# A change to a kernel

A Trainium2 kernel in raw Bass. Each change is traced through the code before it is run; then its result is given, and at the end why.

## The inputs

The reference program's inputs, by name, type and shape:

~~~text
x: float32 [8, 100, 128]
ctx_1024: float32 [8, 1444, 128]
ctxb_2048x8: float32 [8, 1444, 8]
mask_1x1xSxS2_bk0: bool [1, 1, 100, 1444]
g_xattn: float32 [2]
g_ffn: float32 [2]
L0_xattn_Wq: float32 [128, 128]
L0_xattn_bq: float32 [128]
L0_xattn_Wk: float32 [128, 128]
L0_xattn_bk: float32 [128]
L0_xattn_Wv: float32 [128, 128]
L0_xattn_bv: float32 [128]
L0_xattn_Wo: float32 [128, 128]
L0_xattn_bo: float32 [128]
L0_ffn_gate_weight: float32 [64, 128]
L0_ffn_e_bias: float32 [64]
L0_ffn_w1: float32 [64, 64, 128]
L0_ffn_w2: float32 [64, 128, 64]
L0_ffn_w3: float32 [64, 64, 128]
L0_ffn_shared_gate: float32 [128, 128]
L0_ffn_shared_up: float32 [128, 128]
L0_ffn_shared_down: float32 [128, 128]
L1_xattn_Wq: float32 [128, 128]
L1_xattn_bq: float32 [128]
L1_xattn_Wk: float32 [128, 128]
L1_xattn_bk: float32 [128]
L1_xattn_Wv: float32 [128, 128]
L1_xattn_bv: float32 [128]
L1_xattn_Wo: float32 [128, 128]
L1_xattn_bo: float32 [128]
L1_ffn_router_w: float32 [8, 128]
L1_ffn_gate_w: float32 [8, 352, 128]
L1_ffn_up_w: float32 [8, 352, 128]
L1_ffn_down_w: float32 [8, 128, 352]
~~~

## The kernel

This version passes the check below. Parts that the changes do not touch are left out, as marked.

~~~python
from contextlib import ExitStack
import concourse.bass as bass
from concourse import mybir
F32 = mybir.dt.float32
F32R = mybir.dt.float32r
BF16 = mybir.dt.bfloat16
U8 = mybir.dt.uint8
ALU = mybir.AluOpType
ACT = mybir.ActivationFunctionType
AX = mybir.AxisListType.X
B, S, D = 8, 100, 128
NK = 1444
KEY_TILE = 121
KEY_TILES = -(-NK // KEY_TILE)
LAST_ROWS = NK - (KEY_TILES - 1) * KEY_TILE
NKP = KEY_TILES * KEY_TILE
H, DH, G, J = 16, 8, 4, 4
HQ = H * S
GQ = J * S
CHUNKS = [(0, 482), (482, 482), (964, 480)]
V_CHUNKS = 3
V_PER = KEY_TILES // V_CHUNKS
SCALE = float(DH) ** -0.5
BIG = 1e30
EPS = 1e-5
TOK = B * S
HALF = TOK // 2
HB = B // 2
E0, F0 = 64, 64
NG, PER_G, TOP_G, TOP_E = 8, 8, 4, 8
CAP = 128.0
ROUTE_SCALE = 2.5
UNITS0 = E0 // 2 + 1
E1, I1 = 8, 352
UNITS1 = E1 * I1 // 128
STRETCHES = [128 // F0, 16]
SPREADS = [2, 1]
RING = 4
MAX_W = 482
MAX_STARTS = [0, MAX_W, NK - MAX_W]
MAX_PAIR, MAX_THIRD, MAX_CHUNK = range(3)
MAX_QUADS = [[q for j in range(J) for q in ((MAX_PAIR, j, 0), (MAX_PAIR, j, 2), (MAX_THIRD, j, 2))],
             [(MAX_CHUNK, j, c) for j in range(J) for c in range(3)]]
QUADS = len(MAX_QUADS[0])
QUADS_AHEAD = 2
ROW_SLOT = QUADS - QUADS_AHEAD
TURN_OUT_SLOT, TURN_BACK_SLOT, OUT_SLOT, K_SLOT, V_SLOT = 1, 2, 3, 4, 7
FIRST_K_AFTER, FIRST_K_TAKEN = [1, 3, 5], [2, 4, 6]
TAIL, OUT_TAKEN = 2, 2
MASK_ROWS = 31
PARTS = {"a": (0, 6), "b": (6, 8)}
TURN_SLOT, LOGITS_SLOT = 4, 6
def rows_of(t):
    return KEY_TILE if t < KEY_TILES - 1 else LAST_ROWS
def landed(n, slot, ring, each):
    return n * (each // ring) + (each - slot * (each // ring))
CONSTS_EARLY = ["wk0", "bk0", "wv0", "ident", "wq0", "bq0", "head4_mask", "first"]
CONSTS_LATE = ["head_mask", "bv0", "gates", "wo0", "bo0", "before", "tie_mask", "wr0", "ebias",
               "wk1", "bk1", "wv1", "wq1", "bq1", "bv1", "wo1", "bo1", "wr1"]
PE_STEPS = ["xnT0_0", "xnT0_1", "any_b", "q0_0", "q0_1",
            "xnT1a_0", "xnT1a_1", "logits0a", "xnT1b", "logits0b", "ranks", "wT0", "moe_sum0", "y0_0", "y0_1", "xnT2_0", "xnT2_1", "q1_0", "q1_1",
            "xnT3a_0", "xnT3a_1", "logits1a", "xnT3b", "logits1b", "wT1", "moe_sum1", "y1_0", "y1_1"]
ACT_STEPS = ["root0", "xnT0_0", "xnT0_1", "tanh", "energy_exp",
             "root1a", "xnT1a_0", "xnT1a_1", "router0a", "root1b", "xnT1b", "router0b", "wT0", "yT0",
             "root2", "xnT2_0", "xnT2_1",
             "root3a", "xnT3a_0", "xnT3a_1", "root3b", "xnT3b", "router1", "wT1", "yT1"]
PE_MARK = {name: i + 1 for i, name in enumerate(PE_STEPS)}
ACT_MARK = {name: i + 1 for i, name in enumerate(ACT_STEPS)}
def flamingo(nc, a, out, scratch):
    with ExitStack() as ctx:
        def sb(name, shape, dt=F32):
            return ctx.enter_context(nc.sbuf_tensor(name, shape, dt))
        def sem(name):
            return ctx.enter_context(nc.semaphore(name))
        ident = sb("ident", [128, 128])
# ... lines 76 to 78 left out
        first = sb("first", [128, S])
        before = sb("before", [100, S])
# ... lines 81 to 83 left out
        zero_b = sb("zero_b", [128, 512], BF16)
# ... lines 85 to 98 left out
        xres = sb("xres", [100, B, D])
# ... lines 100 to 154 left out
        wb = [sb(f"wb{i}", [128, TOK]) for i in range(RING)]
# ... lines 156 to 158 left out
        x_hi, x_lo = over(qsel, 0, [128, TOK], F32R), over(qsel, TOK, [128, TOK], F32R)
        h_hi = [over(qsel, 2 * TOK + v * HALF, [128, HALF], F32R) for v in range(2)]
        h_lo = [over(qsel, 3 * TOK + v * HALF, [128, HALF], F32R) for v in range(2)]
        w_hi = [over(qst[k // 2], k % 2 * 768, [128, 3, 128], F32R) for k in range(RING)]
        w_lo = [over(qst[k // 2], k % 2 * 768 + 384, [128, 3, 128], F32R) for k in range(RING)]
        yT = over(vaug[0], 0, [128, TOK])
        rt = [over(ctxT[0], 0, [100, B * E0]), over(ctxT[0], B * E0, [100, B * E0])]
        rsc = over(ctxT[1], 0, [100, B * E0])
        rw = over(ctxT[1], B * E0, [100, B * E0])
# ... lines 168 to 173 left out
        wT = over(vaug[1], 0, [64, TOK])
        ps = ctx.enter_context(nc.psum_tensor("ps", [128, 2, 512], F32))
        pm = ctx.enter_context(nc.psum_tensor("pm", [128, 4, 512], F32))
        po = ctx.enter_context(nc.psum_tensor("po", [128, 512], F32))
        pc = ctx.enter_context(nc.psum_tensor("pc", [128, 512], F32))
# ... lines 179 to 193 left out
        dve_done = sem("dve_done")
        act_done = sem("act_done")
        pe_done = sem("pe_done")
        pool_init = sem("pool_init")
        A = [dict((n, sem(f"{n}{l}")) for n in (
# ... lines 199 to 205 left out
        M = [dict((n, sem(f"m{n}{l}")) for n in (
# ... lines 207 to 210 left out
            M[l]["wb_in"] = [sem(f"wb_in{l}_{i}") for i in range(RING)]
        out_done = sem("out_done")
        block = ctx.enter_context(nc.Block())
        marks = {}
# ... lines 215 to 217 left out
            def step(ins, name=None):
                n[0] += 1
                ins.then_inc(dve_done, 1)
                dve.wait_ge(dve_done, n[0])
                if name:
                    marks[name] = n[0]
# ... lines 224 to 246 left out
            def first_k_low(l):
                for c, (lo, w) in enumerate(CHUNKS):
                    dve.wait_ge(A[l]["khi_ready"], c + 1)
                    nc.vector.scalar_tensor_tensor(klo[0][:, lo:lo + w], first_k_bank[c][:, 0:w], bk[l][:, 0:1],
                                                   khi[0][:, lo:lo + w], ALU.add, ALU.subtract)\
                        .then_inc(A[l]["klo_ready"], 1)
# ... lines 253 to 260 left out
            def mask_fill():
                several([nc.vector.tensor_scalar(negq[:], mask_u[:], 1.0, any_two[:, 0:1], ALU.subtract, ALU.mult),
                         nc.vector.tensor_copy(ident_b[:], ident[:])])
# ... lines 264 to 291 left out
                def k_low(b, c):
                    lo, w = CHUNKS[c]
                    dve.wait_ge(s["khi_ready"], b * 3 + (c + 1))
                    nc.vector.scalar_tensor_tensor(klo[b % 2][:, lo:lo + w], pc[:, 0:w], bk[l][:, 0:1],
                                                   khi[b % 2][:, lo:lo + w], ALU.add, ALU.subtract)\
                        .then_inc(s["klo_ready"], 1)
# ... lines 298 to 330 left out
                def take_back(b):
                    dve.wait_ge(s["tail_ready"], 3 * b + 2)
                    nc.vector.tensor_copy(onormT[:], pc[:, 0:S]).then_inc(s["onormT_ready"], 1)
                def add_out(b):
                    dve.wait_ge(s["tail_ready"], 3 * b + 3)
                    nc.vector.tensor_tensor(xres[:, b, :], pc[0:S, 0:D], xres[:, b, :], ALU.add)\
                        .then_inc(s["tail_step"], 1)
# ... lines 338 to 383 left out
            def weights_low(l, u, slot):
                dve.wait_ge(M[l]["w_high"], u + 1)
                nc.vector.tensor_tensor(w_lo[slot], wts[slot][:], w_hi[slot], ALU.subtract).then_inc(M[l]["w_low"], 1)
            def experts(l):
                m = M[l]
                def hidden_low(u, v):
                    dve.wait_ge(m["h_high"], u * 2 + (v + 1))
                    nc.vector.tensor_tensor(h_lo[v], hw[v], h_hi[v], ALU.subtract).then_inc(m["h_low"], 1)
                def prod(u, v):
                    dve.wait_ge(m["silu_done"], u * 2 + (v + 1))
                    dve.wait_ge(m["up_ready"], u * 2 + (v + 1))
                    if not (isinstance(u, int) and u == 0):
                        dve.wait_ge(m["weighted"], u * 2 + (v - 1))
                    nc.vector.tensor_tensor(tu[v], pm[:, 2 + v, 0:HALF], sg[v], ALU.mult)\
                        .then_inc(m["prod_done"], 1)
                units = (UNITS0, UNITS1)[l]
                def unit(u, slot):
                    for v in range(2):
                        if not (isinstance(u, int) and u == 0):
                            hidden_low(u - 1, v)
                        prod(u, v)
                    if not (isinstance(u, int) and u + 2 >= units):
                        weights_low(l, u + 2, (slot + 2) % RING)
                unit(0, 0)
                unit(1, 1)
                for i in range((units - 4) // RING):
                    for k in range(RING):
                        unit(i * RING + (k + 2), (k + 2) % RING)
                for u in range((units - 4) // RING * RING + 2, units):
                    unit(u, u % RING)
                for v in range(2):
                    hidden_low(units - 1, v)
                for v in range(2):
                    dve.wait_ge(pe_done, PE_MARK[f"y{l}_{v}"])
                    xh = xres[:, v * HB:(v + 1) * HB, :]
                    step(nc.vector.scalar_tensor_tensor(
                        xh, ps[0:S, v, :].rearrange("p (b d) -> p b d", d=D), tgates[0:S, 2 + l:3 + l], xh,
                        ALU.mult, ALU.add), f"moe_out{l}_{v}")
            def split_tokens(l, part):
                b0, b1 = PARTS[part]
                cols = slice(b0 * S, b1 * S)
                dve.wait_ge(act_done, ACT_MARK[f"xnT{2 * l + 1}{part}" + ("_1" if part == "a" else "")])
                step(nc.vector.tensor_copy(x_hi[:, cols], xnT[:, cols]))
                step(nc.vector.tensor_tensor(x_lo[:, cols], xnT[:, cols], x_hi[:, cols], ALU.subtract), f"tokens{l}{part}")
# ... lines 428 to 510 left out
        def _(pool):
# ... lines 512 to 517 left out
            def attention(l):
# ... lines 519 to 552 left out
                def prep(b, par):
                    score_queries(b, par)
                    if b + 1 < B:
                        max_queries(b + 1)
                    for c in range(V_CHUNKS):
                        values(b, c, par)
                if l == 1:
                    pool.wait_ge(pe_done, PE_MARK["y0_1"])
                    for i in range(2):
                        nc.gpsimd.memset(vaug[i][:], 1.0).then_inc(pool_init, 1)
                    pool.wait_ge(pool_init, 10)
                pool.wait_ge(consts_early, len(CONSTS_EARLY) * 16)
                pool.wait_ge(dve_done, marks[f"qhi{l}"])
                max_queries(0)
                max_queries(1)
                if l == 0:
                    pool.wait_ge(consts_late, len(CONSTS_LATE) * 16)
                else:
                    pool.wait_ge(dve_done, marks["gate_ready"])
                for c in range(V_CHUNKS):
                    values(0, c, 0)
                pool.wait_ge(s["qsel_in"], 3 * G * 16)
                score_queries(0, 0)
                if l == 0:
                    pool.wait_ge(mask_in, 48)
                    pool.wait_ge(dve_done, marks["any_b"])
                    nc.gpsimd.tensor_scalar(negT[:], maskT_u[:], 1.0, BIG, ALU.subtract, ALU.mult).then_inc(pool_init, 1)
                    pool.wait_ge(pool_init, 7)
                    nc.gpsimd.tensor_tensor(negT[:], negT[:], any_b[0:KEY_TILE, :].unsqueeze(1)
                                            .broadcast_to([KEY_TILE, KEY_TILES, S]), ALU.mult).then_inc(pool_init, 1)
                prep(1, 1)
                for i in range((B - 2) // 2):
                    for k in range(2):
                        prep(i * 2 + (2 + k), k)
            def experts(l):
                m = M[l]
                def weigh(u, slot):
                    pool.wait_ge(m["wb_in"][slot], landed(u, slot, RING, 16 * SPREADS[l]))
                    for v in range(2):
                        pool.wait_ge(m["prod_done"], u * 2 + (v + 1))
                        if not (isinstance(u, int) and u == 0):
                            pool.wait_ge(m["h_low"], u * 2 + (v - 1))
                        nc.gpsimd.tensor_tensor(hw[v], tu[v], wb[slot][:, v * HALF:(v + 1) * HALF],
                                                ALU.mult).then_inc(m["weighted"], 1)
                units = (UNITS0, UNITS1)[l]
                weigh(0, 0)
                for i in range((units - 1) // RING):
                    for k in range(RING):
                        weigh(i * RING + (k + 1), (k + 1) % RING)
                for u in range((units - 1) // RING * RING + 1, units):
                    weigh(u, u % RING)
# ... lines 604 to 608 left out
        def _(act):
            n = [0]
            def step(ins, name):
                n[0] += 1
                ins.then_inc(act_done, 1)
                assert ACT_MARK[name] == n[0], (name, n[0])
            def root_all(p):
                act.wait_ge(dve_done, marks[f"var{p}"])
                step(nc.scalar.activation(rstd[:], var[:], ACT.Sqrt), f"root{p}")
            def transposed(p):
                for v in range(2):
                    act.wait_ge(pe_done, PE_MARK[f"xnT{p}_{v}"])
                    step(nc.scalar.copy(xnT[:, v * HALF:(v + 1) * HALF].rearrange("p (b q) -> p b q", q=S),
                                        ps[:, v, :].rearrange("p (b q) -> p b q", q=128)[:, :, 0:S]), f"xnT{p}_{v}")
            def part_turned(p, v):
                act.wait_ge(pe_done, PE_MARK[f"xnT{p}a_{v}"])
                b0, b1 = v * HB, min((v + 1) * HB, PARTS["a"][1])
                step(nc.scalar.copy(xnT[:, b0 * S:b1 * S].rearrange("p (b q) -> p b q", q=S),
                                    pm[:, v, 0:(b1 - b0) * 128].rearrange("p (b q) -> p b q", q=128)[:, :, 0:S]),
                     f"xnT{p}a_{v}")
            def root(p, part):
                b0, b1 = PARTS[part]
                act.wait_ge(dve_done, marks[f"var{p}{part}"])
                step(nc.scalar.activation(rstd[:, b0:b1], var[:, b0:b1], ACT.Sqrt), f"root{p}{part}")
# ... lines 633 to 641 left out
            def router0(part):
                b0, b1 = PARTS[part]
                act.wait_ge(pe_done, PE_MARK[f"logits0{part}"])
                step(nc.scalar.activation(rsc[:, b0 * E0:b1 * E0], logits_of[part][0:S, 0:(b1 - b0) * E0], ACT.Exp,
                                          scale=-1.0), f"router0{part}")
            def attention(l):
# ... lines 648 to 663 left out
                def max_row(b):
                    act.wait_ge(s["maxrow_ready"], b + 1)
                    if b >= 1:
                        act.wait_ge(s["mrow_in"][(b - 1) % 2], landed(b - 1, (b - 1) % 2, 2, 16))
                    nc.scalar.activation(mrow[:], pc[0:H, 0:S], ACT.Identity, scale=-1.0).then_inc(s["mrow_ready"], 1)
                def v_raw(b, c):
                    act.wait_ge(s["vproj_done"], b * 3 + (c + 1))
                    act.wait_ge(s["v_written"], (b * 3 + c - 1) * (1, 2)[l])
                    nc.scalar.copy(vraw[(c + b) % 2][:].rearrange("p t n -> p (t n)"), pc[0:KEY_TILE, :])\
                        .then_inc(s["vraw_ready"], 1)
                def outputs(b):
                    act.wait_ge(s["pv_done"], b * KEY_TILES + KEY_TILES)
                    if b >= 1:
                        act.wait_ge(s["onorm_ready"], b)
                    nc.scalar.copy(oraw[:], po[:, 0:GQ]).then_inc(s["oraw_ready"], 1)
# ... lines 679 to 709 left out
                outputs(B - 1)
            def weights_high(l, u, slot):
                m = M[l]
                act.wait_ge(m["w_in"][slot], landed(u, slot, RING, 16))
                if not (isinstance(u, int) and u < RING):
                    act.wait_ge(m["down_done"], u * 2 - (2 * RING - 2))
                nc.scalar.copy(w_hi[slot], wts[slot][:]).then_inc(m["w_high"], 1)
            def silu(l, u, v):
                m = M[l]
                act.wait_ge(m["gate_ready"], u * 2 + (v + 1))
                if not (isinstance(u, int) and u == 0):
                    act.wait_ge(m["prod_done"], u * 2 + (v - 1))
                nc.scalar.activation(sg[v], ps[:, v, 0:HALF], ACT.Silu).then_inc(m["silu_done"], 1)
            def experts(l):
                m = M[l]
                def hidden_high(u, v):
                    act.wait_ge(m["weighted"], u * 2 + (v + 1))
                    if not (isinstance(u, int) and u == 0):
                        act.wait_ge(m["down_done"], u * 2 + (v - 1))
                    nc.scalar.copy(h_hi[v], hw[v]).then_inc(m["h_high"], 1)
                units = (UNITS0, UNITS1)[l]
                def unit(u, slot):
                    for v in range(2):
                        if not (isinstance(u, int) and u == 0):
                            hidden_high(u - 1, v)
                        if not (isinstance(u, int) and u == 0):
                            silu(l, u, v)
                    if not (isinstance(u, int) and u + 2 >= units):
                        weights_high(l, u + 2, (slot + 2) % RING)
                unit(0, 0)
                unit(1, 1)
                for i in range((units - 4) // RING):
                    for k in range(RING):
                        unit(i * RING + (k + 2), (k + 2) % RING)
                for u in range((units - 4) // RING * RING + 2, units):
                    unit(u, u % RING)
                for v in range(2):
                    hidden_high(units - 1, v)
                act.wait_ge(pe_done, PE_MARK[f"moe_sum{l}"])
                step(nc.scalar.copy(yT.rearrange("p (v n) -> p v n", v=2), pm[:, 0:2, 0:HALF]), f"yT{l}")
            def first_k(l):
                for c, (lo, w) in enumerate(CHUNKS):
                    act.wait_ge(A[l]["kproj_done"], c + 1)
                    nc.scalar.activation(khi[0][:, lo:lo + w], first_k_bank[c][:, 0:w], ACT.Identity, bias=bk[l][:, 0:1])\
                        .then_inc(A[l]["khi_ready"], 1)
            def first_v(l):
# ... lines 756 to 762 left out
            root_all(0)
            act.wait_ge(consts_early, len(CONSTS_EARLY) * 16)
            first_k(0)
            transposed(0)
# ... lines 767 to 773 left out
            for i in range(2):
                nc.scalar.copy(qst[i][96:128, :].rearrange("p (h q) -> p h q", q=S),
                               first[96:128, :].unsqueeze(1).broadcast_to([32, H, S])).then_inc(first_ready, 1)
            act.wait_ge(consts_late, len(CONSTS_LATE) * 16)
            step(nc.scalar.activation(tgates[:], gates[:], ACT.Tanh), "tanh")
            first_v(0)
            attention(0)
            rest_turned(1)
            router0("b")
            silu(0, 0, 0)
            silu(0, 0, 1)
            act.wait_ge(pe_done, PE_MARK["wT0"])
            step(nc.scalar.copy(wT.rearrange("p (v b q) -> p v b q", v=2, q=S),
                                pm[0:E0, 0:2, :].rearrange("p v (b q) -> p v b q", q=128)[:, :, :, 0:S]), "wT0")
            experts(0)
            first_k(1)
            root_all(2)
            transposed(2)
            first_v(1)
            attention(1)
            rest_turned(3)
            act.wait_ge(dve_done, marks["logits_sub"])
            step(nc.scalar.activation(rt[0][:, 64:128], rt[0][:, 0:64], ACT.Exp), "router1")
            silu(1, 0, 0)
            silu(1, 0, 1)
            act.wait_ge(pe_done, PE_MARK["wT1"])
            step(nc.scalar.copy(wT[0:E1, :].rearrange("p (v b q) -> p v b q", v=2, q=S),
                                pm[0:E1, 0:2, :].rearrange("p v (b q) -> p v b q", q=128)[:, :, :, 0:S]), "wT1")
            experts(1)
        @block.tensor
        def _(pe):
            n = [0]
            def step(ins, name):
                n[0] += 1
                ins.then_inc(pe_done, 1)
                assert PE_MARK[name] == n[0], (name, n[0])
            def transpose_tokens(p):
                for v in range(2):
                    pe.wait_ge(dve_done, marks[f"xn{p}_{v}"])
                    for b in range(HB):
                        mm = nc.tensor.transpose(ps[:, v, b * 128:b * 128 + S], xn[:, v * HB + b, :], ident[0:S, 0:S])
                    step(mm, f"xnT{p}_{v}")
            def queries(l):
                for v in range(2):
                    pe.wait_ge(act_done, ACT_MARK[f"xnT{2 * l}_{v}"])
                    step(nc.tensor.matmul(ps[:, v, 0:HALF], wq[l][:], xnT[:, v * HALF:(v + 1) * HALF],
                                          start=True, stop=True), f"q{l}_{v}")
            def first_k(l):
                s = A[l]
                pe.wait_ge(s["ctx_in"][0], 16)
                for c, (lo, w) in enumerate(CHUNKS):
                    nc.tensor.matmul(first_k_bank[c][:, 0:w], wk[l][:], ctxT[0][:, lo:lo + w], start=True,
                                     stop=True).then_inc(s["kproj_done"], 1)
            def first_v(l):
                s = A[l]
                for c in range(V_CHUNKS):
                    for i in range(V_PER):
                        t = c * V_PER + i
                        mm = nc.tensor.matmul(first_v_bank[c][0:KEY_TILE, i * 128:(i + 1) * 128],
                                              ctxT[0][:, t * KEY_TILE:(t + 1) * KEY_TILE], wv[l][:],
                                              start=True, stop=True)
                    mm.then_inc(s["vproj_done"], 1)
            def turn(p, part):
                b0, b1 = PARTS[part]
                for lo in range(b0, b1, HB):
                    v = (lo - b0) // HB
                    pe.wait_ge(dve_done, marks[f"xn{p}{part}_{v}"])
                    for b in range(lo, min(lo + HB, b1)):
                        dst = pm[:, v, :] if part == "a" else ps[:, 0, :]
                        mm = nc.tensor.transpose(dst[:, (b - lo) * 128:(b - lo) * 128 + S], xn[:, b, :], ident[0:S, 0:S])
                    step(mm, f"xnT{p}{part}" + (f"_{v}" if part == "a" else ""))
            def logits(l, part):
                w, e = ((wr0, E0), (wr1, E1))[l]
                b0, b1 = PARTS[part]
                pe.wait_ge(act_done, ACT_MARK[f"xnT{2 * l + 1}{part}" + ("_1" if part == "a" else "")])
                for b in range(b0, b1):
                    dst, i = (logits_of[part], b - b0) if l == 0 else (logits_at, b)
                    mm = nc.tensor.matmul(dst[0:S, i * e:(i + 1) * e], xnT[:, b * S:(b + 1) * S], w[:],
                                          start=True, stop=True)
                step(mm, f"logits{l}{part}")
# ... lines 854 to 929 left out
                def weigh(b, t):
                    r = rows_of(t)
                    pe.wait_ge(s["probs_ready"], (b * KEY_TILES + t) * G + G)
                    if t == 0:
                        pe.wait_ge(s["v_written"], (b * 3 + 3) * (1, 2)[l])
                        if b >= 1:
                            pe.wait_ge(s["oraw_ready"], b)
                    for g in range(G):
                        for j in range(J):
                            h = J * g + j
                            mm = nc.tensor.matmul(po[32 * j:32 * j + 32, g * S:(g + 1) * S],
                                                  vaug[b % 2][0:r, t, 9 * h:9 * h + 32],
                                                  probs[t % 2][0:r, h * S:(h + 1) * S],
                                                  start=(t == 0 and g == 0), stop=(t == KEY_TILES - 1),
                                                  tile_position=(0, 32 * j), skip_group_check=True)
                    mm.then_inc(s["pv_done"], 1)
# ... lines 946 to 954 left out
                def turn_back(b):
                    pe.wait_ge(s["onorm_ready"], b + 1)
                    nc.tensor.transpose(pc[:, 0:S], onorm[:], ident[0:S, 0:S]).then_inc(s["tail_ready"], 1)
                def project(b):
                    pe.wait_ge(s["onormT_ready"], b + 1)
                    nc.tensor.matmul(pc[0:S, 0:D], onormT[:], wo[l][:], start=True, stop=True)\
                        .then_inc(s["tail_ready"], 1)
# ... lines 962 to 1007 left out
                turn_out(B - 1)
                turn_back(B - 1)
                project(B - 1)
            def experts(l, opening=False):
                m = M[l]
                units = (UNITS0, UNITS1)[l]
                def product(dst, hi, lo, x_high, x_low, alone):
                    for k, (w, x) in enumerate(((hi, x_high), (lo, x_high), (hi, x_low))):
                        mm = nc.tensor.matmul(dst, w, x, start=(alone and k == 0), stop=(alone and k == 2),
                                              skip_group_check=not alone)
                    return mm
                def gate_up(u, slot):
                    pe.wait_ge(m["w_low"], u + 1)
                    for v in range(2):
                        cols = slice(v * HALF, (v + 1) * HALF)
                        if not (isinstance(u, int) and u == 0):
                            pe.wait_ge(m["prod_done"], u * 2 + (v - 1))
                        product(ps[:, v, 0:HALF], w_hi[slot][:, 0, :], w_lo[slot][:, 0, :], x_hi[:, cols], x_lo[:, cols],
                                True).then_inc(m["gate_ready"], 1)
                        product(pm[:, 2 + v, 0:HALF], w_hi[slot][:, 1, :], w_lo[slot][:, 1, :], x_hi[:, cols],
                                x_lo[:, cols], True).then_inc(m["up_ready"], 1)
                def down(u, slot):
                    for v in range(2):
                        pe.wait_ge(m["h_low"], u * 2 + (v + 1))
                        product(pm[:, v, 0:HALF], w_hi[slot][:, 2, :], w_lo[slot][:, 2, :], h_hi[v], h_lo[v],
                                False).then_inc(m["down_done"], 1)
                if opening:
                    pe.wait_ge(dve_done, marks[f"tokens{l}b"])
                    gate_up(0, 0)
                    return
                pe.wait_ge(act_done, ACT_MARK[f"wT{l}"])
                for v in range(2):
                    nc.tensor.matmul(pm[:, v, 0:HALF], zero_b[:, 0:128], zero_b[:, 0:HALF], start=True, stop=False,
                                     skip_group_check=True)
                for i in range((units - 1) // RING):
                    for k in range(RING):
                        gate_up(i * RING + (k + 1), (k + 1) % RING)
                        down(i * RING + k, k)
                for u in range((units - 1) // RING * RING, units):
                    if u + 1 < units:
                        gate_up(u + 1, (u + 1) % RING)
                    down(u, u % RING)
                for v in range(2):
                    mm = nc.tensor.matmul(pm[:, v, 0:HALF], zero_b[:, 0:128], zero_b[:, 0:HALF], start=False, stop=True,
                                          skip_group_check=True)
                step(mm, f"moe_sum{l}")
                pe.wait_ge(act_done, ACT_MARK[f"yT{l}"])
                for v in range(2):
                    for b in range(HB):
                        mm = nc.tensor.transpose(ps[0:S, v, b * D:(b + 1) * D], yT[:, (v * HB + b) * S:(v * HB + b + 1) * S],
                                                 ident[:])
                    step(mm, f"y{l}_{v}")
            def weights_across(l, e):
                pe.wait_ge(dve_done, marks[f"weights{l}"])
                w3 = rw[:, 0:B * e].rearrange("p (b e) -> p b e", e=e)
                for b in range(B):
                    mm = nc.tensor.transpose(pm[0:e, b // HB, (b % HB) * 128:(b % HB) * 128 + S], w3[:, b, :],
                                             ident[0:S, 0:S])
                step(mm, f"wT{l}")
            pe.wait_ge(consts_early, len(CONSTS_EARLY) * 16)
            pe.wait_ge(pool_init, 3)
            first_k(0)
            transpose_tokens(0)
            pe.wait_ge(dve_done, marks["any_diag"])
            pe.wait_ge(A[0]["klo_ready"], 3)
            step(nc.tensor.matmul(pc[:, 0:S], ones_f[0:S, :], any_diag[:], start=True, stop=True), "any_b")
            queries(0)
            first_v(0)
            pe.wait_ge(dve_done, marks["any_b"])
            pe.wait_ge(pool_init, 6)
            pe.wait_ge(consts_late, len(CONSTS_LATE) * 16)
            attention(0)
            turn(1, "b")
            logits(0, "b")
            experts(0, opening=True)
            pe.wait_ge(dve_done, marks["chosenb"])
            for b in range(B):
                for c in range(b + 1):
                    mm = nc.tensor.matmul(pc[0:S, b * E0:(b + 1) * E0], (before_b[:] if c == b else ones_b[0:S, 0:S]),
                                          rsel_b[:, c, :], start=(c == 0), stop=(c == b))
            step(mm, "ranks")
            weights_across(0, E0)
            experts(0)
            first_k(1)
            transpose_tokens(2)
            queries(1)
            first_v(1)
            attention(1)
            turn(3, "b")
            logits(1, "b")
            experts(1, opening=True)
            weights_across(1, E1)
            experts(1)
        @block.sync
        def _(sp):
            sp.dma_start(xres[:], a["x"].rearrange("b q d -> q b d")).then_inc(x_in, 16)
            def context(l, b, par):
                s = A[l]
                if not (isinstance(b, int) and b < 2):
                    sp.wait_ge(s["vproj_done"], b * 3 - 3)
                sp.dma_start(ctxT[par][:, 0:NK], a["ctxT"][bass.ds(b, 1)].rearrange("a p n -> p (a n)"))\
                    .then_inc(s["ctx_in"][par], 16)
# ... lines 1110 to 1118 left out
            def row(l, b):
                sp.wait_ge(A[l]["mrow_ready"], b + 1)
                if l == 0 and b == 0:
                    sp.wait_ge(first_ready, 2)
                sp.dma_start(qst[b % 2][96:97, :].bitcast(F32),
                             mrow[:].bitcast(F32)).then_inc(A[l]["mrow_in"][b % 2], 16)
# ... lines 1125 to 1145 left out
            def energies():
                en = tmpf[0:KEY_TILE, 0:B * KEY_TILES * 8].rearrange("p (b t e) -> p b t e", b=B, e=8)
                for b in range(B):
                    sp.dma_start(en[:, b, 0:KEY_TILES - 1, :],
                                 a["ctxb"][b, 0:full].rearrange("(t p) e -> p t e", p=KEY_TILE)).then_inc(energy_in, 16)
                    sp.dma_start(en[0:LAST_ROWS, b, KEY_TILES - 1, :], a["ctxb"][b, full:NK]).then_inc(energy_in, 16)
            def attention(l):
                if l == 0:
                    sp.wait_ge(dve_done, marks["any_diag"])
                    sp.dma_start(any_s[97:128, :], any_two[0:MASK_ROWS, :]).then_inc(any_in, 16)
                    sp.dma_start(any_s[96:97, :], any_two[0:1, :]).then_inc(any_in, 16)
                stack(l, 0, 0)
                for part, tile, mark in ((0, qhi, "qhi"), (1, qhi, "qhi"), (2, qlo, "q_ready")):
                    sp.wait_ge(dve_done, marks[f"{mark}{l}"])
                    for g in range(G):
                        sp.dma_start(qsel[32 * part:32 * part + 32, g, :].bitcast(F32),
                                     tile[32 * g:32 * g + 32, :].bitcast(F32)).then_inc(A[l]["qsel_in"], 16)
                if l == 0:
                    energies()
                    sp.wait_ge(ones_ready, 1)
                    for i in range(2):
                        for g in range(G):
                            if (i, g) != (0, 0):
                                sp.dma_start(kst[i][96:128, g, :].bitcast(F32), kst[0][96:128, 0, :].bitcast(F32))\
                                    .then_inc(rows_spread, 16)
                context(l, 2, 0)
                stack(l, 1, 1)
                row(l, 0)
                context(l, 3, 1)
                row(l, 1)
                for b in range(2, B):
                    stack(l, b, b % 2)
                    if b + 2 < B:
                        context(l, b + 2, b % 2)
                    row(l, b)
            def experts(l):
                m = M[l]
                units = (UNITS0, UNITS1)[l]
                def weights(u, slot):
                    if not (isinstance(u, int) and u < RING):
                        sp.wait_ge(m["w_low"], u - (RING - 1))
                    sp.dma_start(wts[slot][:], a[f"experts{l}"][bass.ds(u, 1)].rearrange("a p c n -> p (a c) n"))\
                        .then_inc(m["w_in"][slot], 16)
                def spread(u, slot):
                    if not (isinstance(u, int) and u < RING):
                        sp.wait_ge(m["weighted"], u * 2 - (2 * RING - 2))
                    if l == 0:
                        for i in range(2):
                            sp.dma_start(wb[slot][64 * i:64 * i + 64, :],
                                         scratch[0][bass.ds(u * 2 + i, 1), :].broadcast_to([64, TOK]))\
                                .then_inc(m["wb_in"][slot], 16)
                    else:
                        sp.dma_start(wb[slot][:], scratch[1][bass.ds(u * 16, 16), :].unsqueeze(1)
                                     .broadcast_to([16, 8, TOK])).then_inc(m["wb_in"][slot], 16)
                for u in range(RING):
                    weights(u, u)
                sp.wait_ge(act_done, ACT_MARK[f"wT{l}"])
                if l == 0:
                    sp.dma_start(scratch[0][0:E0, :], wT).then_inc(m["w_out"], 16)
                    sp.dma_start(scratch[0][E0:E0 + 2, :].rearrange("a (b n) -> a b n", n=100),
                                 ones_f[0:2, 0:100].unsqueeze(1).broadcast_to([2, 8, 100])).then_inc(m["w_out"], 16)
                    sp.wait_ge(m["w_out"], 32)
                else:
                    per = UNITS1 * STRETCHES[1] // E1
                    sp.dma_start(scratch[1].rearrange("(e s) t -> e s t", s=per),
                                 wT[0:E1, :].unsqueeze(1).broadcast_to([E1, per, TOK])).then_inc(m["w_out"], 16)
                    sp.wait_ge(m["w_out"], 16)
                for u in range(RING):
                    spread(u, u)
                if l == 0:
                    context(1, 0, 0)
                    context(1, 1, 1)
                for i in range((units - RING) // RING):
                    for k in range(RING):
                        weights(i * RING + (RING + k), k)
                        spread(i * RING + (RING + k), k)
                for u in range(units // RING * RING, units):
                    weights(u, u % RING)
                    spread(u, u % RING)
            attention(0)
            experts(0)
            attention(1)
            experts(1)
            sp.wait_ge(dve_done, marks["moe_out1_1"])
            sp.dma_start(out.rearrange("b q d -> q b d"), xres[:]).then_inc(out_done, 16)
            sp.wait_ge(out_done, 16)
_IN = ["x", "ctxT", "ctxb", "mask", "maskT", "experts0", "experts1"] + CONSTS_EARLY + CONSTS_LATE
def kernel(**inputs):
    import numpy as np
    import concourse.bacc as bacc
    from concourse.bass_utils import run_bass_kernel_spmd
    i = {k: np.asarray(v) for k, v in inputs.items()}
    a = {"x": i["x"], "ctxT": i["ctx_1024"].transpose(0, 2, 1), "ctxb": i["ctxb_2048x8"]}
    mask = i["mask_1x1xSxS2_bk0"][0, 0]
    a["mask"], a["maskT"] = mask, mask.T
    f = np.float32
    row = np.arange(128)
    a["ident"] = np.eye(128, dtype=f)
    a["head_mask"] = ((row[:, None] % 32 // DH == np.arange(J)) & (row[:, None] < 96)).astype(f)
    a["first"] = (row[:, None] - 97 == row[:S]).astype(f)
    a["head4_mask"] = (row[:, None] % 32 // DH == np.arange(J)).astype(f)
    a["before"] = (row[:S, None] < row[:S]).astype(f)
    a["tie_mask"] = np.ascontiguousarray(np.broadcast_to((np.arange(8) < np.arange(8)[:, None]).astype(f), (S, 8, 8)))
    a["gates"] = np.broadcast_to(np.concatenate([i["g_xattn"], i["g_ffn"]]), (128, 4))
    for l in range(2):
        w = {n: i[f"L{l}_xattn_W{n}"] for n in "qkvo"}
        if l == 0:
            w = {n: m.T for n, m in w.items()}
        b = {n: i[f"L{l}_xattn_b{n}"] for n in "qkvo"}
        a[f"wq{l}"], a[f"wk{l}"], a[f"wv{l}"] = w["q"], w["k"], w["v"]
        a[f"wo{l}"] = w["o"]
        a[f"bq{l}"], a[f"bk{l}"] = b["q"][:, None], b["k"][:, None]
        a[f"bv{l}"], a[f"bo{l}"] = np.broadcast_to(b["v"], (128, 128)), np.broadcast_to(b["o"], (128, 128))
    a["wr0"], a["wr1"] = i["L0_ffn_gate_weight"].T, i["L1_ffn_router_w"].T
    a["ebias"] = np.broadcast_to(i["L0_ffn_e_bias"], (S, E0))
    ex = np.zeros((UNITS0, 128, 3, 128), f)
    ex[:-1, :, 0] = i["L0_ffn_w1"].reshape(-1, 128, D).transpose(0, 2, 1)
    ex[:-1, :, 1] = i["L0_ffn_w3"].reshape(-1, 128, D).transpose(0, 2, 1)
    ex[:-1, :, 2] = i["L0_ffn_w2"].transpose(0, 2, 1).reshape(-1, 128, D)
    ex[-1, :, 0], ex[-1, :, 1], ex[-1, :, 2] = (i["L0_ffn_shared_gate"].T, i["L0_ffn_shared_up"].T,
                                                i["L0_ffn_shared_down"].T)
    a["experts0"] = ex
    ex = np.zeros((UNITS1, 128, 3, 128), f)
    ex[:, :, 0] = i["L1_ffn_gate_w"].reshape(-1, 128, D).transpose(0, 2, 1)
    ex[:, :, 1] = i["L1_ffn_up_w"].reshape(-1, 128, D).transpose(0, 2, 1)
    ex[:, :, 2] = i["L1_ffn_down_w"].transpose(0, 2, 1).reshape(-1, 128, D)
    a["experts1"] = ex
    nc = bacc.Bacc("TRN2", target_bir_lowering=False, num_devices=1, dynamic_dma_scratch_size=1024)
    arrays, aps = {}, {}
    for name in _IN:
        arr = np.ascontiguousarray(a[name])
        arrays[f"in_{name}"] = arr
        aps[name] = nc.dram_tensor(f"in_{name}", arr.shape, mybir.dt.from_np(arr.dtype), kind="ExternalInput").ap()
    out = nc.dram_tensor("out_dram", (B, S, D), F32, kind="ExternalOutput").ap()
    scratch = [nc.dram_tensor(f"routing{l}", (STRETCHES[l] * (UNITS0, UNITS1)[l], TOK), F32, kind="Internal").ap() for l in range(2)]
    flamingo(nc, aps, out, scratch)
    r = run_bass_kernel_spmd(nc, [arrays], core_ids=[0])
    return r.results[0]["out_dram"]
~~~

## The check

Each version is built for the chip and then run in the instruction-level simulator with its race detector on. The run must end, and the outputs must be finite and agree with the reference within bounds. A version can fail by a data race, a semaphore race, a deadlock, NaN or inf, wrong values, a read of memory that it has not written, or a refusal by the build. The simulator fills memory that was never written with NaN and refuses most reads of bytes that still belong to an earlier tile. The race detector takes semaphore waits and drains, with what follows from them, as order. Queue order serves between TensorE's matmuls and transposes, except in the row-tile case below; on another engine it does not order a compute instruction's write after an earlier compute instruction's read, whatever the distance. It also counts as data races, when nothing orders them, two engines on one PSUM bank and 32-partition quadrant, reads included; two matmuls from different row tiles of one tiling mode into one bank and quadrant; and two Pool instructions in which different Q7 cores both read or both write the same 16 partitions, the cores being counted from each operand's start partition. A wait on an engine's compute instruction covers its earlier compute instructions. Most reads of SBUF or PSUM bytes last written under another tensor's name are refused, padding included.

## Change 1, to the kernel above

~~~diff
--- before.py
+++ after.py
@@ -33,9 +33,21 @@
 UNITS0 = E0 // 2 + 1
 E1, I1 = 8, 352
 UNITS1 = E1 * I1 // 128
-STRETCHES = [128 // F0, 16]
-SPREADS = [2, 1]
+ROUTES = [2 * UNITS0, E1]
 RING = 4
+FIRST_BY_PE = 2
+OPEN_FILL, RANK_FILL = [8, 4], 4
+def pieces(l, u):
+    if l == 0:
+        return [(0, F0, 2 * u), (F0, 128, 2 * u + 1)]
+    lo, hi, out = 128 * u, 128 * u + 128, []
+    for e in range(E1):
+        a, z = max(lo, e * I1), min(hi, (e + 1) * I1)
+        if a < z:
+            out.append((a - lo, z - lo, e))
+    return out
+def spread_landed(l, u):
+    return 16 * sum(len(pieces(l, v)) for v in range(FIRST_BY_PE, u + 1) if v % RING == u % RING)
 MAX_W = 482
 MAX_STARTS = [0, MAX_W, NK - MAX_W]
 MAX_PAIR, MAX_THIRD, MAX_CHUNK = range(3)
@@ -58,12 +70,13 @@
 CONSTS_LATE = ["head_mask", "bv0", "gates", "wo0", "bo0", "before", "tie_mask", "wr0", "ebias",
                "wk1", "bk1", "wv1", "wq1", "bq1", "bv1", "wo1", "bo1", "wr1"]
 PE_STEPS = ["xnT0_0", "xnT0_1", "any_b", "q0_0", "q0_1",
-            "xnT1a_0", "xnT1a_1", "logits0a", "xnT1b", "logits0b", "ranks", "wT0", "moe_sum0", "y0_0", "y0_1", "xnT2_0", "xnT2_1", "q1_0", "q1_1",
-            "xnT3a_0", "xnT3a_1", "logits1a", "xnT3b", "logits1b", "wT1", "moe_sum1", "y1_0", "y1_1"]
+            "xnT1a_0", "xnT1a_1", "logits0a", "xnT1b", "logits0b", "ranks", "wb0_0", "wT0", "wb0_1", "moe_sum0_0", "moe_sum0_1", "y0_0", "y0_1", "xnT2_0", "xnT2_1", "q1_0", "q1_1",
+            "xnT3a_0", "xnT3a_1", "logits1a", "xnT3b", "logits1b", "wb1_0", "wT1", "wb1_1", "moe_sum1_0", "moe_sum1_1", "y1_0", "y1_1"]
 ACT_STEPS = ["root0", "xnT0_0", "xnT0_1", "tanh", "energy_exp",
-             "root1a", "xnT1a_0", "xnT1a_1", "router0a", "root1b", "xnT1b", "router0b", "wT0", "yT0",
+             "root1a", "xnT1a_0", "xnT1a_1", "router0a", "root1b", "xnT1b", "router0b", "wb0_0a", "wb0_0b", "wT0", "wb0_1a", "wb0_1b",
+             "yT0_0", "yT0_1",
              "root2", "xnT2_0", "xnT2_1",
-             "root3a", "xnT3a_0", "xnT3a_1", "root3b", "xnT3b", "router1", "wT1", "yT1"]
+             "root3a", "xnT3a_0", "xnT3a_1", "root3b", "xnT3b", "router1", "wb1_0a", "wb1_0b", "wT1", "wb1_1a", "wb1_1b", "yT1_0", "yT1_1"]
 PE_MARK = {name: i + 1 for i, name in enumerate(PE_STEPS)}
 ACT_MARK = {name: i + 1 for i, name in enumerate(ACT_STEPS)}
 def flamingo(nc, a, out, scratch):
@@ -587,7 +600,10 @@
             def experts(l):
                 m = M[l]
                 def weigh(u, slot):
-                    pool.wait_ge(m["wb_in"][slot], landed(u, slot, RING, 16 * SPREADS[l]))
+                    if u < FIRST_BY_PE:
+                        pool.wait_ge(act_done, ACT_MARK[f"wb{l}_{u}b"])
+                    else:
+                        pool.wait_ge(m["wb_in"][slot], spread_landed(l, u))
                     for v in range(2):
                         pool.wait_ge(m["prod_done"], u * 2 + (v + 1))
                         if not (isinstance(u, int) and u == 0):
@@ -745,8 +761,13 @@
                     unit(u, u % RING)
                 for v in range(2):
                     hidden_high(units - 1, v)
-                act.wait_ge(pe_done, PE_MARK[f"moe_sum{l}"])
-                step(nc.scalar.copy(yT.rearrange("p (v n) -> p v n", v=2), pm[:, 0:2, 0:HALF]), f"yT{l}")
+                for v in range(2):
+                    act.wait_ge(pe_done, PE_MARK[f"moe_sum{l}_{v}"])
+                    step(nc.scalar.copy(yT[:, v * HALF:(v + 1) * HALF], pm[:, v, 0:HALF]), f"yT{l}_{v}")
+            def weights_spread(l, u):
+                act.wait_ge(pe_done, PE_MARK[f"wb{l}_{u}"])
+                step(nc.scalar.copy(wb[u][:, 0:HALF], po[:, 0:HALF]), f"wb{l}_{u}a")
+                step(nc.scalar.copy(wb[u][:, HALF:TOK], pc[:, 0:HALF]), f"wb{l}_{u}b")
             def first_k(l):
                 for c, (lo, w) in enumerate(CHUNKS):
                     act.wait_ge(A[l]["kproj_done"], c + 1)
@@ -782,9 +803,11 @@
             router0("b")
             silu(0, 0, 0)
             silu(0, 0, 1)
+            weights_spread(0, 0)
             act.wait_ge(pe_done, PE_MARK["wT0"])
             step(nc.scalar.copy(wT.rearrange("p (v b q) -> p v b q", v=2, q=S),
                                 pm[0:E0, 0:2, :].rearrange("p v (b q) -> p v b q", q=128)[:, :, :, 0:S]), "wT0")
+            weights_spread(0, 1)
             experts(0)
             first_k(1)
             root_all(2)
@@ -796,9 +819,11 @@
             step(nc.scalar.activation(rt[0][:, 64:128], rt[0][:, 0:64], ACT.Exp), "router1")
             silu(1, 0, 0)
             silu(1, 0, 1)
+            weights_spread(1, 0)
             act.wait_ge(pe_done, PE_MARK["wT1"])
             step(nc.scalar.copy(wT[0:E1, :].rearrange("p (v b q) -> p v b q", v=2, q=S),
                                 pm[0:E1, 0:2, :].rearrange("p v (b q) -> p v b q", q=128)[:, :, :, 0:S]), "wT1")
+            weights_spread(1, 1)
             experts(1)
         @block.tensor
         def _(pe):
@@ -1011,10 +1036,10 @@
             def experts(l, opening=False):
                 m = M[l]
                 units = (UNITS0, UNITS1)[l]
-                def product(dst, hi, lo, x_high, x_low, alone):
+                def product(dst, hi, lo, x_high, x_low, first=True, last=True):
                     for k, (w, x) in enumerate(((hi, x_high), (lo, x_high), (hi, x_low))):
-                        mm = nc.tensor.matmul(dst, w, x, start=(alone and k == 0), stop=(alone and k == 2),
-                                              skip_group_check=not alone)
+                        mm = nc.tensor.matmul(dst, w, x, start=(first and k == 0), stop=(last and k == 2),
+                                              skip_group_check=not (first and last))
                     return mm
                 def gate_up(u, slot):
                     pe.wait_ge(m["w_low"], u + 1)
@@ -1022,23 +1047,25 @@
                         cols = slice(v * HALF, (v + 1) * HALF)
                         if not (isinstance(u, int) and u == 0):
                             pe.wait_ge(m["prod_done"], u * 2 + (v - 1))
-                        product(ps[:, v, 0:HALF], w_hi[slot][:, 0, :], w_lo[slot][:, 0, :], x_hi[:, cols], x_lo[:, cols],
-                                True).then_inc(m["gate_ready"], 1)
+                        product(ps[:, v, 0:HALF], w_hi[slot][:, 0, :], w_lo[slot][:, 0, :], x_hi[:, cols], x_lo[:, cols]
+                                ).then_inc(m["gate_ready"], 1)
                         product(pm[:, 2 + v, 0:HALF], w_hi[slot][:, 1, :], w_lo[slot][:, 1, :], x_hi[:, cols],
-                                x_lo[:, cols], True).then_inc(m["up_ready"], 1)
+                                x_lo[:, cols]).then_inc(m["up_ready"], 1)
                 def down(u, slot):
                     for v in range(2):
                         pe.wait_ge(m["h_low"], u * 2 + (v + 1))
-                        product(pm[:, v, 0:HALF], w_hi[slot][:, 2, :], w_lo[slot][:, 2, :], h_hi[v], h_lo[v],
-                                False).then_inc(m["down_done"], 1)
+                        if u == 0 and v == 0:
+                            pe.wait_ge(act_done, ACT_MARK[f"wT{l}"])
+                        mm = product(pm[:, v, 0:HALF], w_hi[slot][:, 2, :], w_lo[slot][:, 2, :], h_hi[v], h_lo[v],
+                                     u == 0, u == units - 1)
+                        if u < units - 1:
+                            mm.then_inc(m["down_done"], 1)
+                        else:
+                            step(mm, f"moe_sum{l}_{v}")
                 if opening:
                     pe.wait_ge(dve_done, marks[f"tokens{l}b"])
                     gate_up(0, 0)
                     return
-                pe.wait_ge(act_done, ACT_MARK[f"wT{l}"])
-                for v in range(2):
-                    nc.tensor.matmul(pm[:, v, 0:HALF], zero_b[:, 0:128], zero_b[:, 0:HALF], start=True, stop=False,
-                                     skip_group_check=True)
                 for i in range((units - 1) // RING):
                     for k in range(RING):
                         gate_up(i * RING + (k + 1), (k + 1) % RING)
@@ -1048,15 +1075,27 @@
                         gate_up(u + 1, (u + 1) % RING)
                     down(u, u % RING)
                 for v in range(2):
-                    mm = nc.tensor.matmul(pm[:, v, 0:HALF], zero_b[:, 0:128], zero_b[:, 0:HALF], start=False, stop=True,
-                                          skip_group_check=True)
-                step(mm, f"moe_sum{l}")
-                pe.wait_ge(act_done, ACT_MARK[f"yT{l}"])
-                for v in range(2):
+                    pe.wait_ge(act_done, ACT_MARK[f"yT{l}_{v}"])
                     for b in range(HB):
                         mm = nc.tensor.transpose(ps[0:S, v, b * D:(b + 1) * D], yT[:, (v * HB + b) * S:(v * HB + b + 1) * S],
                                                  ident[:])
                     step(mm, f"y{l}_{v}")
+            def weights_spread(l, e, u):
+                if u == 0:
+                    pe.wait_ge(dve_done, marks[f"weights{l}"])
+                else:
+                    pe.wait_ge(act_done, ACT_MARK[f"wb{l}_{u - 1}b"])
+                w3 = rw[:, 0:B * e].rearrange("p (b e) -> p b e", e=e)
+                for b in range(B):
+                    dst = (po, pc)[b // HB][:, b % HB * S:(b % HB + 1) * S]
+                    rows = [x for lo, hi, x in pieces(l, u)]
+                    mm = nc.tensor.matmul(dst, w3[:, b, rows[0]:rows[-1] + 1].unsqueeze(2)
+                                          .broadcast_to([S, len(rows), 128 // len(rows)]), ident[0:S, 0:S],
+                                          start=True, stop=True)
+                step(mm, f"wb{l}_{u}")
+            def keep_clock(count):
+                for k in range(count):
+                    nc.tensor.matmul(po[:, 0:HALF], w_hi[0][:, 0, :], x_hi[:, 0:HALF], start=True, stop=True)
             def weights_across(l, e):
                 pe.wait_ge(dve_done, marks[f"weights{l}"])
                 w3 = rw[:, 0:B * e].rearrange("p (b e) -> p b e", e=e)
@@ -1080,13 +1119,17 @@
             turn(1, "b")
             logits(0, "b")
             experts(0, opening=True)
+            keep_clock(OPEN_FILL[0])
             pe.wait_ge(dve_done, marks["chosenb"])
             for b in range(B):
                 for c in range(b + 1):
                     mm = nc.tensor.matmul(pc[0:S, b * E0:(b + 1) * E0], (before_b[:] if c == b else ones_b[0:S, 0:S]),
                                           rsel_b[:, c, :], start=(c == 0), stop=(c == b))
             step(mm, "ranks")
+            keep_clock(RANK_FILL)
+            weights_spread(0, E0, 0)
             weights_across(0, E0)
+            weights_spread(0, E0, 1)
             experts(0)
             first_k(1)
             transpose_tokens(2)
@@ -1096,7 +1139,10 @@
             turn(3, "b")
             logits(1, "b")
             experts(1, opening=True)
+            keep_clock(OPEN_FILL[1])
+            weights_spread(1, E1, 0)
             weights_across(1, E1)
+            weights_spread(1, E1, 1)
             experts(1)
         @block.sync
         def _(sp):
@@ -1189,14 +1235,9 @@
                 def spread(u, slot):
                     if not (isinstance(u, int) and u < RING):
                         sp.wait_ge(m["weighted"], u * 2 - (2 * RING - 2))
-                    if l == 0:
-                        for i in range(2):
-                            sp.dma_start(wb[slot][64 * i:64 * i + 64, :],
-                                         scratch[0][bass.ds(u * 2 + i, 1), :].broadcast_to([64, TOK]))\
-                                .then_inc(m["wb_in"][slot], 16)
-                    else:
-                        sp.dma_start(wb[slot][:], scratch[1][bass.ds(u * 16, 16), :].unsqueeze(1)
-                                     .broadcast_to([16, 8, TOK])).then_inc(m["wb_in"][slot], 16)
+                    for lo, hi, e in pieces(l, u):
+                        sp.dma_start(wb[slot][lo:hi, :], scratch[l][e:e + 1, :].broadcast_to([hi - lo, TOK]))\
+                            .then_inc(m["wb_in"][slot], 16)
                 for u in range(RING):
                     weights(u, u)
                 sp.wait_ge(act_done, ACT_MARK[f"wT{l}"])
@@ -1206,13 +1247,12 @@
                                  ones_f[0:2, 0:100].unsqueeze(1).broadcast_to([2, 8, 100])).then_inc(m["w_out"], 16)
                     sp.wait_ge(m["w_out"], 32)
                 else:
-                    per = UNITS1 * STRETCHES[1] // E1
-                    sp.dma_start(scratch[1].rearrange("(e s) t -> e s t", s=per),
-                                 wT[0:E1, :].unsqueeze(1).broadcast_to([E1, per, TOK])).then_inc(m["w_out"], 16)
+                    sp.dma_start(scratch[1][:, :], wT[0:E1, :]).then_inc(m["w_out"], 16)
                     sp.wait_ge(m["w_out"], 16)
-                for u in range(RING):
+                for u in range(FIRST_BY_PE, RING):
                     spread(u, u)
                 if l == 0:
+                    sp.wait_ge(act_done, ACT_MARK["wb0_1b"])
                     context(1, 0, 0)
                     context(1, 1, 1)
                 for i in range((units - RING) // RING):
@@ -1226,9 +1266,11 @@
             experts(0)
             attention(1)
             experts(1)
-            sp.wait_ge(dve_done, marks["moe_out1_1"])
-            sp.dma_start(out.rearrange("b q d -> q b d"), xres[:]).then_inc(out_done, 16)
-            sp.wait_ge(out_done, 16)
+            for v in range(2):
+                sp.wait_ge(dve_done, marks[f"moe_out1_{v}"])
+                sp.dma_start(out[v * HB:(v + 1) * HB].rearrange("b q d -> q b d"), xres[:, v * HB:(v + 1) * HB, :])\
+                    .then_inc(out_done, 16)
+            sp.wait_ge(out_done, 32)
 _IN = ["x", "ctxT", "ctxb", "mask", "maskT", "experts0", "experts1"] + CONSTS_EARLY + CONSTS_LATE
 def kernel(**inputs):
     import numpy as np
@@ -1277,7 +1319,7 @@
         arrays[f"in_{name}"] = arr
         aps[name] = nc.dram_tensor(f"in_{name}", arr.shape, mybir.dt.from_np(arr.dtype), kind="ExternalInput").ap()
     out = nc.dram_tensor("out_dram", (B, S, D), F32, kind="ExternalOutput").ap()
-    scratch = [nc.dram_tensor(f"routing{l}", (STRETCHES[l] * (UNITS0, UNITS1)[l], TOK), F32, kind="Internal").ap() for l in range(2)]
+    scratch = [nc.dram_tensor(f"routing{l}", (ROUTES[l], TOK), F32, kind="Internal").ap() for l in range(2)]
     flamingo(nc, aps, out, scratch)
     r = run_bass_kernel_spmd(nc, [arrays], core_ids=[0])
     return r.results[0]["out_dram"]
~~~

### Trace

1. The diff, hunk by hunk.
 - Constants: `ROUTES`, `FIRST_BY_PE = 2`, `OPEN_FILL`, `RANK_FILL`, `pieces`, `spread_landed` replace `STRETCHES`, `SPREADS`.
 - `PE_STEPS`, `ACT_STEPS`: new `wb*` steps; `moe_sum` and `yT` split by half.
 - Pool `weigh`: units 0 and 1 wait on `act_done`, later ones on `wb_in`.
 - ACT: `yT` copied by halves from `pm` 0 and 1; `weights_spread` copies `po` and `pc` into `wb[u]`; two calls per layer.
 - PE: `product` flags; `down` opens and closes `pm` 0/1 itself; zero matmuls removed; `weights_spread` and `keep_clock` write `po`/`pc`.
 - SP: spreads by pieces from `scratch[l]`, starting at unit 2; a wait before `context(1, ...)`; two output DMAs.
 - Host: `scratch` has 66 and 8 rows.

2. Do the step marks follow program order? PE layer 0 runs ranks, `weights_spread` 0, `weights_across`, `weights_spread` 1, then the last `down` steps for v=0 and v=1: ranks, wb0_0, wT0, wb0_1, moe_sum0_0, moe_sum0_1, y0_0, y0_1. That equals the list. ACT runs wb0_0a, wb0_0b, wT0, wb0_1a, wb0_1b, yT0_0, yT0_1, also equal. Layer 1 matches, after router1. The asserts hold.

3. `down_done` no longer rises for the last unit. Layer 0 has 33 units, so units 0 to 31 give 64. The largest wait, `hidden_high(32, 1)`, asks 32*2+0 = 64. Layer 1: 22 units give 42, and `hidden_high(21, 1)` asks 42. `weights_high` asks less (u=32: 58). No wait starves.

4. Accumulation in `pm` 0/1. `down(0)` sends start on k=0 only, middle units neither flag, the last unit stop on k=2. The Trainium skill's PSUM page says `first_mm` clears the bank's bits on the written quadrants and later matmuls add where a bit is set; M=128 covers all four, and each v owns a bank. Between, `gate_up` writes only `ps` 0/1 and `pm` 2/3. Does the opening overwrite `wT`'s source? `if u == 0 and v == 0: pe.wait_ge(act_done, ACT_MARK[f"wT{l}"])` stands before both banks' first writes, and that ACT copy is the last reader of both.

5. `gate_up(1, 1)` can now issue before the wT copy. It waits `w_low >= 2` and `prod_done >= 1`, then 2. `prod(0, v)` waited `silu_done` and `up_ready`, so `ps[:, v]` and `pm[:, 2 + v]` have been read. It touches neither `pm` 0/1 nor `wT`.

6. New matmul shapes. Layer 0, unit 0: `pieces` is (0,64,0),(64,128,1), so the stationary is [100, 2, 64] with a repeated last step: 128 columns, K=100. Moving is `ident[0:100, 0:100]`, output [128, 100] fp32, giving `rw[q, row]` on each partition. Batches 0–3 land in `po` columns 0–399, 4–7 in `pc`; ACT puts these in `wb[u]` columns 0–399 and 400–799, the layout `weigh` slices. Unit 1 uses experts 2 and 3. Layer 1: 352 rows per expert, so units 0 and 1 are wholly expert 0, [100, 1, 128]. The unequal 96/32 split first occurs at unit 2, which is spread by DMA. A zero step in the free dimension is an ordinary step/count pair under the SBUF page, dim 0 remaining the partition.

7. Who else uses `po` and `pc`? `weights_spread(l, ., 0)` waits `weights{l}`; DVE has by then consumed ranks (layer 0) and `add_out` (layer 1) from `pc`. Unit 1 waits `wb{l}_0b`, ACT's second copy, which covers its earlier one. `weights_across`, between them, writes `pm`, so no bank is shared with the ACT copies. After unit 1, `down(1)` needs `h_low`, which needs `weighted`, which needs `wb{l}_1b`; hence `first_k` in layer 1 cannot meet an open read.

8. `keep_clock` writes `po` straight after `gate_up(0, 0)`. Operands: `w_hi[0]` is complete through `w_low >= 1`, `x_hi` through `tokens{l}b`. The last attention reader is ACT's `outputs(B - 1)`; PE's later `turn_back(B - 1)` waits `onorm_ready`, which rests on `oraw`. Could part-b logits still sit in `po`, with `router0("b")` unread? `logits_of` and `logits_at` are defined in left-out lines. `logits_at` collects part a during the last batch's PV accumulation, where a start in `po` would clear its bits, so it is not `po`; `logits_of["b"]` stays undecided by the printed lines, and no conflict is shown.

9. `wb` by Pool. Units 0/1 wait `wb{l}_{u}b`, so all 800 columns are written under the name `wb`. `spread_landed(0, 2)` = 32, (0, 4) = 32 (unit 0 excluded), (0, 6) = 64, (0, 32) = 256: exactly slot 0's eight spreads of two DMAs. Layer 1: u=2 has two pieces (96 and 32 rows), so 32; u=6 crosses none (768–896 lies inside expert 2, 704–1056), so 48. `spread(4)` waits `weighted >= 2`, after both halves of unit 0 were read; every next spread in a slot likewise follows Pool's use, so intermediate values cannot mix. Layer 1's ACT write of `wb[0]` follows layer 0's last `weighted`, awaited by `hidden_high`.

10. `weigh(0)` may now precede the wT copy. It needs `tu` and `wb[0]` and writes `hw[0]`, `hw[1]`. Their overlays are left out. `rw` is still being read by PE then, but `rw` is in `ctxT[1]`, which SP refills during these experts, so `hw` cannot sensibly live there.

11. `ctxT` refill: `weights_spread(0, E0, 1)` reads `rw` after wT0, beyond SP's old wait. `sp.wait_ge(act_done, ACT_MARK["wb0_1b"])` stands before `context(1, 0, 0)` and `context(1, 1, 1)`; ACT's copy waited PE's wb0_1. Nothing PE or ACT needs for that mark comes from SP later, so there is no cycle.

12. DRAM: layer 0 rows 0–63 from `wT`, 64–65 ones; unit 32 reads 64 and 65. Layer 1 writes 8 rows, reads e up to 7 at unit 21. `w_out` waits 32 and 16 match the DMAs.

13. Tail. `yT` half 0 is copied from `pm` 0 while PE may still fill `pm` 1: separate banks. The transposes wait per half; `ps[:, v]` was last read by `silu`, before `moe_sum`. Output DMA v=0 reads `xres` batches 0–3 after `moe_out1_0`, while DVE writes 4–7; the final wait is 32 for two DMAs.

14. Weighing: counts, marks and lifetimes close. The riskiest new access is the read of `rw` by `weights_spread(0, E0, 1)` against the context refill, closed by SP's wait on `wb0_1b`. What remains open is the unseen bank of the part-b logits and acceptance of the repeated stationary pattern; neither is shown to fail. The forecast is a pass.

Verdict before the run: it passes the check (chance of passing: 82 in 100).

### Result

The version was refused by the build.

~~~text
AssertionError: matmul: the stationary operand (lhsT) lowers to [[1452, 100], [1, 2], [0, 64]], which must be a [K, M] pattern with exactly one free dimension (got 3 dims including the partition dim); slice or rearrange lhsT so its free dims merge (the compiler back end: "RHS AP can only have one free dimension")
  line 1323, in kernel: flamingo(nc, aps, out, scratch)
  line 828, in flamingo: @block.tensor
  line 1130, in _: weights_spread(0, E0, 0)
  line 1092, in weights_spread: mm = nc.tensor.matmul(dst, w3[:, b, rows[0]:rows[-1] + 1].unsqueeze(2)
~~~

## Trying a fix

The message refuses the stationary operand of `weights_spread(0, E0, 0)`: `[[1452, 100], [1, 2], [0, 64]]` is 100 partitions with two free dimensions, and a stationary may have one. `pieces(0, 0)` has two entries, so `rows` is `[0, 1]`, and the change's `unsqueeze(2)` and `broadcast_to([S, len(rows), 128 // len(rows)])` repeat each of two experts 64 times. Step 1 and step 0 cannot merge. Unit 1 of layer 0 builds the same form. Step 6 took it as legal; step 14 left it open. One repair is one expert per stationary. One matmul per piece supplies this: a single column repeated `hi - lo` times, written to partitions `lo:hi` with its column tile. It needs no staging buffer, and also serves layer 1's single piece. The other printed stationaries are plain slices.

~~~diff
--- before.py
+++ after.py
@@ -1089,8 +1089,7 @@
                 for b in range(B):
                     dst = (po, pc)[b // HB][:, b % HB * S:(b % HB + 1) * S]
-                    rows = [x for lo, hi, x in pieces(l, u)]
-                    mm = nc.tensor.matmul(dst, w3[:, b, rows[0]:rows[-1] + 1].unsqueeze(2)
-                                          .broadcast_to([S, len(rows), 128 // len(rows)]), ident[0:S, 0:S],
-                                          start=True, stop=True)
+                    for lo, hi, x in pieces(l, u):
+                        mm = nc.tensor.matmul(dst[lo:hi, :], w3[:, b, x:x + 1].broadcast_to([S, hi - lo]),
+                                              ident[0:S, 0:S], start=True, stop=True, tile_position=(0, lo))
                 step(mm, f"wb{l}_{u}")
             def keep_clock(count):
~~~

Each stationary becomes `[[1452, 100], [0, 64]]`, or 128 columns in layer 1, with one free dimension. The pieces share row tile 0 and use column tiles 0 and 64, so queue order holds, and the last matmul still carries the mark. New risks are acceptance of a lone zero step and of a 64-column tile. The refusal may also have hidden a race of `keep_clock` in `po` with unread part-b logits, whose bank is not printed. A pass is more likely. Chance of passing: 76 in 100.

The patched version passed the check.

The run confirms that one-expert stationaries build and that values and ordering pass, with no race of `keep_clock` in `po`; the patched version was not run on a chip. The patch cures the fault and keeps the change's spreading by TensorE. It gives up the single matmul per batch in layer 0: units 0 and 1 now take 16 each instead of 8.

## Why change 1 failed

The deciding rule comes from the message: a stationary operand is [K, M] with one free dimension, narrower than the SBUF page's general layout for engine operands. By the Trainium skill's PSUM page each start clears bits only in the quadrants it writes, so the two pieces do not disturb each other. Before the change no matmul repeated these rows: broadcast DMAs filled `wb`, and `weights_across` passed `w3[:, b, :]`, with one free dimension.

On a chip. The build refuses this version, so no program exists and nothing reaches a chip.

The trace in hindsight. Step 6 went wrong. It worked out the operand correctly, "[100, 2, 64] with a repeated last step: 128 columns", then closed it with "A zero step in the free dimension is an ordinary step/count pair under the SBUF page". The zero step was not the difficulty: the patched version passes with one. The second free dimension was, and the step took a general layout as enough for a matmul's stationary side. Printed code could prompt the test: the other stationary operands, such as `w_hi[slot][:, 0, :]`, `w3[:, b, :]`, `onormT[:]` and the `ctxT[0]` slices, each have a single free run.

Step 14 then listed "acceptance of the repeated stationary pattern" as open yet weighed it as a pass. Layer 1's units 0 and 1 have one expert, so their repeat is a single run of 128, which the patched version writes directly. The other point left open, the bank of the part-b logits, brought no failure in the run. The recounted marks and semaphore totals in steps 2, 3, 9 and 12 stand.

To carry over. When a change feeds a matmul a stationary operand built by slicing and broadcasting, write out its step and count pairs and check that the free dims merge into one; an expert step of 1 followed by a repeat step of 0 does not.
